# A change to a kernel

A Trainium2 kernel in raw Bass. Each change is traced through the code before it is run; then its result is given, and at the end why.

## The inputs

The reference program's inputs, by name, type and shape:

~~~text
L0_attn_x: float32 [4, 1024, 128]
L0_attn_Wq: float32 [128, 128]
L0_attn_bq: float32 [128]
L0_attn_Wk: float32 [128, 128]
L0_attn_bk: float32 [128]
L0_attn_Wv: float32 [128, 128]
L0_attn_bv: float32 [128]
L0_attn_Wo: float32 [128, 128]
L0_attn_bo: float32 [128]
L0_attn_rel_key: float32 [256, 8]
L0_ffn_w1_w: float32 [512, 128]
L0_ffn_w1_s: float32 [512]
L0_ffn_w2_w: float32 [512, 128]
L0_ffn_w2_s: float32 [512]
L0_ffn_h1_w: float32 [512, 512]
L0_ffn_h1_s: float32 [512]
L0_ffn_h2_w: float32 [512, 512]
L0_ffn_h2_s: float32 [512]
L0_ffn_w3_w: float32 [128, 512]
L0_ffn_w3_s: float32 [128]
~~~

## The kernel

This version passes the check below. Parts that the changes do not touch are left out, as marked.

~~~python
import concourse.bass as bass
from concourse import mybir
from contextlib import ExitStack
F32 = mybir.dt.float32
F32R = mybir.dt.float32r
BF16 = mybir.dt.bfloat16
ALU = mybir.AluOpType
ACT = mybir.ActivationFunctionType
AX = mybir.AxisListType
B, S, E = 4, 1024, 128
HD, H = 8, 16
P = 256
HID = 512
TOK = B * S
BLK = 128
NB = S // BLK
HG = 4
UNITS = B * H // HG
PARTS = 3
ROWS = PARTS * PARTS * HD
KROWS = 96
EPS = 1e-5
SCALE = float(HD) ** -0.5
# ... lines 24 to 29 stand in the diff
    [(2, 2, 2, 0), (3, 3, 2, 2)],
    [(6, 6, 1, 0), (7, 7, 1, 1), (2, 6, 1, 2), (3, 7, 1, 3)],
    [(4, 4, 2, 0), (5, 5, 2, 2)],
    [(0, 5, 2, 0), (0, 3, 1, 2), (4, 7, 1, 3)],
# ... lines 34 to 42 left out
MOVED = {1: 0, 2: 2, 4: 4, NG - 1: 0}
FAR = [2 * i for i in range(8)]
NEAR = [2 * i + 3 for i in range(8)]
EVENW, ODDW = 16, 7
EVENB = 8 * EVENW + 2
TCOLS = 4 * BLK
SLOTS = 3
SCOLS = 2 * TCOLS
PBUFS = 4
UH = 2 * HG
NU = B * H // UH
HPS = HG // 2
# ... lines 55 to 57 left out
QB = UH * NB
RCH = SCOLS // QB
FILL = BLK // RCH
MCH = 2
MASKS = FILL // MCH
BG = H // HG
DROW = B * H * S
FC = 512
NC = S // FC
NT = FC // 128
NZ = 4
# ... lines 69 to 77 stand in the diff
    return isinstance(u, int) and u == 0
def ap(handle, offset, dims):
    return bass.AP(handle, offset, dims)
def wait_alone(eng, sem, value, passed):
    eng.wait_ge(sem, value)
    eng.sem_inc(passed, 1)
# ... lines 84 to 87 left out
def statistics(nc, dve, st, mv, rs, src, chain, at, alone):
# ... lines 89 to 91 left out
    wait_alone(dve, chain, at, alone)
# ... lines 93 to 95 left out
    dve.wait_ge(chain, at + 1)
    nc.vector.tensor_scalar(rs[:, :], mv[:, :, 1], EPS, None, ALU.add).then_inc(chain, 1)
def normalised(nc, dve, ffn, n, which, src):
    at = n * PRE + 6 + 5 * which
    dve.wait_ge(ffn.r_sd, n * 2 + which + 1)
    nc.vector.reciprocal(ffn.rs[:, :], ffn.rs[:, :]).then_inc(ffn.r_dv, 1)
    dve.wait_ge(ffn.r_dv, at)
    for t in range(NB):
        last = nc.vector.tensor_scalar(ffn.y[:, t, :], src[:, t, :], ffn.mv[:, t, 0:1], ffn.rs[:, t:t + 1],
                                       ALU.subtract, ALU.mult)
    last.then_inc(ffn.r_dv, 1)
def attention_ffn(nc, x, Wq, bq, Wk, bk, Wv, bv, Wo, bo, rel, w1, s1, w2, s2, h1, sh1, h2, sh2, w3, s3, out):
    with ExitStack() as ctx:
        ctx.enter_context(nc.allow_non_contiguous_dma(reason="small parameters"))
        build(nc, ctx, x, Wq, bq, Wk, bk, Wv, bv, Wo, bo, rel, w1, s1, w2, s2, h1, sh1, h2, sh2, w3, s3, out)
def build(nc, ctx, x, Wq, bq, Wk, bk, Wv, bv, Wo, bo, rel, w1, s1, w2, s2, h1, sh1, h2, sh2, w3, s3, out):
    def sb(name, shape, dt=F32, where=ctx):
        return where.enter_context(nc.sbuf_tensor(name, shape, dt))
    def ps(name, shape, where=ctx):
        return where.enter_context(nc.psum_tensor(name, shape, F32))
    def sem(name):
        return ctx.enter_context(nc.semaphore(name))
    q_dram = nc.dram_tensor("q_dram", [PARTS, HD, B * H, S], BF16, kind="Internal")
    qr_dram = nc.dram_tensor("qr_dram", [PARTS, HD, B * H, S], BF16, kind="Internal")
    k_dram = nc.dram_tensor("k_dram", [HD, PARTS, B * H, S], BF16, kind="Internal")
# ... lines 121 to 124 left out
    ident = sb("ident", [128, 128])
# ... lines 126 to 129 left out
    s1_c, s2_c, sh1_c, sh2_c = (sb(n, [128, HC]) for n in ("s1_c", "s2_c", "sh1_c", "sh2_c"))
    s3_c = sb("s3_c", [128, 1])
    WEIGHTS = [("w1", w1, HC, E), ("w2", w2, HC, E), ("h1", h1, HC, HID), ("h2", h2, HC, HID), ("w3", w3, 1, HID)]
    a_small = sem("a_small")
    a_wl = [sem(f"a_wl{n}") for n in range(len(WEIGHTS))]
    def load_weight(n):
        nc.sync.dma_start(ffn.nat[n][:, :, :], WEIGHTS[n][1].rearrange("(r p) c -> p r c", p=128)).then_inc(a_wl[n], 16)
    flags = sb("flags", [1, 2], mybir.dt.int32)
    operands = ExitStack()
    q_sb = [sb(f"q_sb{p}", [KROWS, HG * S], BF16, operands) for p in range(2)]
    ffn = First()
    ffn.loaded = a_wl
    rows = ExitStack()
    ffn.y = sb("y", [128, NB, 128], F32, rows)
    ffn.oT = sb("oT", [128, S], F32, rows)
    ffn.x1T_hi = sb("x1T_hi", [128, S], F32R, rows)
    ffn.x1_first = sb("x1_first", [128, NB, 128], F32, rows)
    rows.close()
    sb("y_room", [128, NB, 128], F32, rows)
    ffn.x1T_lo = sb("x1T_lo", [128, S], F32R, rows)
    rows.close()
    q_rows = sb("q_rows", [ROWS, UH * S], BF16, operands)
    k_sb = [sb(f"k_sb{p}", [KROWS, HG * S], BF16, operands) for p in range(2)]
    v_sb = [sb(f"v_sb{p}", [128, NB, HG * 32], F32, operands) for p in range(2)]
    even = ExitStack()
    even_b = sb("even_b", [128, EVENB * BLK], F32, even)
    even.close()
    one = ExitStack()
    wq_sb, wk_sb, wv_sb = (sb(n, [128, 128], F32, one) for n in ("wq_sb", "wk_sb", "wv_sb"))
    rel_n = sb("rel_n", [128, P // 128, HD], F32, one)
    pads = sb("pads", [128, 2, 512], BF16, one)
    rel_s = sb("rel_s", [HD, P], F32, one)
    rel_r = sb("rel_r", [HD, P], F32, one)
    rel_p = sb("rel_p", [HD, PARTS, P], BF16, one)
    x_all = sb("x_all", [128, TOK], F32, one)
    xh = sb("xh", [128, NB, 128], F32, one)
    stats = sb("stats", [128, NB, 6], F32, one)
# ... lines 167 to 180 stand in the diff
    hmask = sb("hmask", [128, 2 * GAP], F32, one)
    hneg = sb("hneg", [128, 2 * GAP], F32, one)
    k_ext = sb("k_ext", [128, 2], F32, one)
    k_sel = sb("k_sel", [128, 2, 2 * GAP], F32, one)
    gap_max = sb("gap_max", [128, B], F32, one)
    gap_one = sb("gap_one", [128, 1], F32, one)
# ... lines 187 to 192 stand in the diff
    q_turned = sb("q_turned", [128, PARTS, S], BF16, one)
# ... lines 194 to 200 stand in the diff
    s_gtr = sem("s_gtr")
    s_gs = sem("s_gs")
    s_gst = sem("s_gst")
    s_gld = sem("s_gld")
# ... lines 205 to 221 left out
    s_rst = sem("s_rst")
# ... lines 223 to 229 left out
    s_vst = sem("s_vst")
    s_every = sem("s_every")
    s_wabs, s_wany = sem("s_wabs"), sem("s_wany")
    s_qst, s_kst, s_mst = sem("s_qst"), sem("s_kst"), sem("s_mst")
# ... lines 234 to 242 left out
    sp = nc.sync
    def load_rows(u, half):
        width = S // 2
        for copy in range(PARTS):
            to = ap(q_rows, copy * (UH * S) + half * width, [[PARTS * UH * S, PARTS * HD], [S, UH], [1, width]])
            sp.dma_start(to, ap(qr_dram, u * (UH * S) + half * width,
                                [[DROW, PARTS * HD], [S, UH], [1, width]])).then_inc(t_qr[half], 16)
    def load_q(u, hg):
# ... lines 251 to 256 stand in the diff
        own = PARTS * HD
        for copy in range(PARTS):
            sp.dma_start(k_sb[hg][copy * own:(copy + 1) * own, :],
                         ap(k_dram, (u * 2 + hg) * (HG * S), [[DROW, own], [1, HG * S]])).then_inc(t_k[hg], 16)
    def turned_view(to, part):
        return to[:, part, :].rearrange("p (r i) -> p r i", i=NB)
    def untouched_view(got, part):
        return got[:, part, :].rearrange("p (i r) -> p r i", i=NB)
    def sync_one(sp):
        def tokens(b):
            sp.dma_start(x_all[:, b * S:(b + 1) * S].rearrange("p (t e) -> p t e", e=E),
                         ap(x.tensor, b * (S * E), [[E, 128], [128 * E, NB], [1, E]])).then_inc(s_xin, 16)
        tokens(0)
        sp.dma_start(rel_n[:, :, :], ap(rel.tensor, 0, [[HD, 128], [128 * HD, P // 128], [1, HD]])).then_inc(s_relt, 16)
        for dst, src in ((wq_sb[:, :], Wq), (wk_sb[:, :], Wk), (wv_sb[:, :], Wv)):
# ... lines 272 to 282 stand in the diff
        sp.wait_ge(s_gst, 32)
        sp.dma_start(g_ext[:, :], ap(gx_dram, 0, [[0, H], [3, HD], [1, 3]])).then_inc(s_gld, 16)
        sp.wait_ge(s_pool, 3)
        sp.dma_start(rel_w[0:ROWS, 0:P], ap(g_dram, 0, [[0, PARTS], [P, HD * PARTS], [1, P]])).then_inc(s_rw, 16)
        sp.dma_start(rel_w[0:ROWS, P:P + BLK],
                     ap(g_dram, 0, [[0, PARTS], [P, HD * PARTS], [1, BLK]])).then_inc(s_rw, 16)
# ... lines 289 to 292 left out
        for p in range(2):
            for rows, dst, which in ((ROWS + MPARTS, q_sb[p], 0), (ROWS, k_sb[p], 1)):
                n = KROWS - rows
                sp.dma_start(ap(dst, rows * (HG * S), [[HG * S, n], [512, HG * S // 512], [1, 512]]),
# ... lines 297 to 307 stand in the diff
        def store(b, to, rows, part, got, done):
            sp.dma_start(ap(to, rows[0] * part + b * (H * S), [[S, H], [rows[1], HD], [1, S]]),
                         got[:, part, :]).then_inc(done, 16)
        def turned(b, part):
            sp.wait_ge(s_turned, b * PARTS + part + 1)
            store(b, qr_dram, (HD * DROW, DROW), part, q_turned, s_rst)
# ... lines 314 to 325 stand in the diff
                store(b, k_dram, (DROW, PARTS * DROW), part, k_parts, s_kst)
                if not last:
                    turned(b, part)
        batches(batch)
        shift(B - 1)
        for part in range(PARTS):
            turned(B - 1, part)
        sp.wait_ge(s_qst, 16 * PARTS * B)
        sp.wait_ge(s_rst, 16 * PARTS * B)
        sp.wait_ge(s_kst, 16 * PARTS * B)
        sp.wait_ge(s_mst, 16 * B)
        sp.wait_ge(s_gap, B + 3)
    def gpsimd_one(pool):
# ... lines 339 to 341 left out
        step(nc.gpsimd.memset(ident[:, :], 0.0), 1)
        step(nc.gpsimd.affine_select(out=ident[:, :], in_=ident[:, :], compare_op=ALU.not_equal, fill=1.0,
                                     base=0, pattern=[[-1, 128]], channel_multiplier=1), 2)
        step(nc.gpsimd.memset(rel_w[64:KROWS, :], 0.0), 3)
        step(nc.gpsimd.memset(hmask[:, :], 1.0), 4)
        step(nc.gpsimd.affine_select(out=hmask[:, :], in_=hmask[:, :], compare_op=ALU.is_ge, fill=0.0,
                                     base=0, pattern=[[0, 2], [-HD, GAP]], channel_multiplier=1), 5)
        step(nc.gpsimd.affine_select(out=hmask[:, :], in_=hmask[:, :], compare_op=ALU.is_ge, fill=0.0,
                                     base=HD - 1, pattern=[[0, 2], [HD, GAP]], channel_multiplier=-1), 6)
        step(nc.gpsimd.memset(hneg[:, :], 0.0), 7)
        step(nc.gpsimd.memset(gap_one[:, :], 0.0), 8)
        nc.gpsimd.memset(pads[:, 0, :], 0.0)
        step(nc.gpsimd.memset(pads[:, 1, :], 1.0), 9)
        for p in range(2):
# ... lines 356 to 361 stand in the diff
                if b > 0 and part == 0:
                    pool.wait_ge(s_rst, 16 * PARTS * b)
                nc.gpsimd.tensor_copy(turned_view(q_turned, part), untouched_view(q_parts, part)).then_inc(s_turned, 1)
            if b == 1:
# ... lines 366 to 372 stand in the diff
        def layernorm(b, first, meanwhile=None):
            tile = lambda t: x_all[:, b * S + t * E:b * S + (t + 1) * E] if isinstance(b, int) \
                else x_all[:, bass.ds(b * S + t * E, E)]
            dve.wait_ge(s_xin, b * 16 + 16)
# ... lines 377 to 384 left out
            nc.vector.tensor_scalar(var_e[:, :], mv[:, :, 1], EPS, None, ALU.add).then_inc(s_ln, 1)
# ... lines 386 to 390 left out
            nc.vector.scalar_tensor_tensor(out=nmr[:, :], in0=mv[:, :, 0], scalar=-1.0, in1=rstd[:, :],
                                           op0=ALU.mult, op1=ALU.mult).then_inc(s_ln, 1)
            dve.wait_ge(s_ln, b * LNS + 5)
            if not first:
                dve.wait_ge(s_tr, b * 2)
            for t in range(NB):
                last = nc.vector.tensor_scalar(xh[:, t, :], tile(t), rstd[:, t:t + 1], nmr[:, t:t + 1],
                                               ALU.mult, ALU.add)
            last.then_inc(s_xh, 1)
        def gap(b):
            dve.wait_ge(s_u, b * 2 + 2)
            nc.vector.tensor_reduce(out=gap_max[GAP:GAP + H, bass.ds(b, 1)], in_=p_tr[GAP:GAP + H, :], op=ALU.max,
                                    axis=AX.X).then_inc(s_gap, 1)
        def shift_rest(b):
            dve.wait_ge(s_mneg, b * 2 + 2)
# ... lines 406 to 416 stand in the diff
        def low_k(b):
            dve.wait_ge(s_mid, b * 2 + 2)
            nc.vector.tensor_tensor(k_parts[:, 2, :], k_rest[:, :], k_parts[:, 1, :], ALU.subtract).then_inc(s_low, 1)
        def batch(b, first, last_batch):
            if not last_batch:
                layernorm(b + 1, False, None if first else lambda: gap(b - 1))
            else:
                gap(b - 1)
            if not first:
# ... lines 426 to 430 left out
            if first:
                dve.wait_ge(s_gld, 16)
            nc.vector.tensor_tensor(k_ext[:, :], k_ext[:, :], g_ext[:, 0:2], ALU.add).then_inc(s_kx, 1)
# ... lines 434 to 436 left out
            if not first:
                dve.wait_ge(s_u, b * 2)
            for e in range(2):
                last = nc.vector.tensor_scalar(k_sel[:, e, :], hmask[:, :], k_ext[:, e:e + 1], None, ALU.mult)
            last.then_inc(s_sel, 1)
            dve.wait_ge(s_qf, b + 1)
            nc.vector.scalar_tensor_tensor(out=own[:, :], in0=kf[:, :], scalar=g_ext[:, 2:3], in1=qf[:, :],
                                           op0=ALU.add, op1=ALU.mult).then_inc(s_own, 1)
# ... lines 445 to 455 left out
        rel_t = p_v[0:HD, 0:P]
# ... lines 457 to 464 left out
        dve.wait_ge(s_gs, 5)
        nc.vector.tensor_tensor(rel_r[:, :], rel_s[:, :], rel_p[:, 0, :], ALU.subtract).then_inc(s_gs, 1)
        dve.wait_ge(s_gs, 6)
        nc.vector.tensor_copy(rel_p[:, 1, :], rel_r[:, :]).then_inc(s_gs, 1)
# ... lines 469 to 475 stand in the diff
        batches(batch)
        dve.wait_ge(s_wabs, CHECKS)
        nc.vector.tensor_scalar(low_max[:, :], low_max[:, :], 0.0, None, ALU.is_gt).then_inc(s_wany, 1)
        gap(B - 1)
# ... lines 480 to 482 left out
        nc.vector.tensor_reduce(out=gap_one[GAP:GAP + H, :], in_=gap_max[GAP:GAP + H, :], op=ALU.max,
# ... lines 484 to 486 left out
        shift_rest(B - 1)
        low_q(B - 1)
        dve.wait_ge(s_gsum, 1)
# ... lines 490 to 495 stand in the diff
                dve.wait_ge(s_low, B * 2 - 1)
            nc.vector.tensor_copy(turned_view(q_turned, part), untouched_view(q_parts, part)).then_inc(s_turned, 1)
        dve.wait_ge(s_gap, B + 3)
        dve.wait_ge(s_low, B * 2)
    def scalar_one(act):
# ... lines 501 to 503 left out
        def transposed(b, first):
            if not first:
# ... lines 506 to 508 left out
                nc.scalar.activation(xT[:, j * 512:(j + 1) * 512], p_tr[:, j * 512:(j + 1) * 512],
                                     ACT.Identity).then_inc(s_xT, 1)
        def low_bits(i):
# ... lines 512 to 519 stand in the diff
        def batch(b, first, last_batch):
            if not first and not last_batch:
                root(b + 1)
            act.wait_ge(s_q, b + 1)
            if not first:
                act.wait_ge(s_rest, b * 2)
                act.wait_ge(s_u, b * 2)
            nc.scalar.activation(qf[:, :], p_q[:, :], ACT.Identity, bias=bq_c[:, 0:1]).then_inc(s_qf, 1)
            act.wait_ge(s_k, b + 1)
# ... lines 529 to 534 stand in the diff
            nc.scalar.activation(q_pos[:, :], qf[:, :], ACT.Relu).then_inc(s_pos, 1)
            if last_batch:
                for c in range(FIRST_BEFORE):
                    copy_act(act, "even", c)
            if not first:
                act.wait_ge(s_turned, b * PARTS)
                act.wait_ge(s_qst, b * (16 * PARTS))
                act.wait_ge(s_kst, b * (16 * PARTS))
            nc.scalar.activation(q_parts[:, 0, :], qf[:, :], ACT.Identity).then_inc(s_hi, 1)
            act.wait_ge(s_kf, b + 1)
            nc.scalar.activation(k_parts[:, 0, :], kf[:, :], ACT.Identity).then_inc(s_hi, 1)
            act.wait_ge(s_rest, b * 2 + 1)
# ... lines 547 to 567 stand in the diff
        act.wait_ge(s_vst, B)
    def tensor_one(pe):
        pe.wait_ge(s_pool, 2)
        def transposes(b, first):
# ... lines 572 to 574 left out
            elif not first:
# ... lines 576 to 578 left out
            for t in range(NB):
                last = nc.tensor.transpose(p_tr[:, t * 128:(t + 1) * 128], xh[:, t, :], ident[:, :])
                if t % 4 == 3:
                    last.then_inc(s_tr, 1)
        def project_qk(b, first):
            pe.wait_ge(s_xT, b * 2 + 2)
            for bank, w, done, left in ((p_q, wq_sb, s_q, s_qf), (p_k, wk_sb, s_k, s_kf)):
                if not first:
# ... lines 587 to 590 left out
                last.then_inc(done, 1)
        def project_v(b, first):
            if not first:
                pe.wait_ge(s_vst, b)
# ... lines 595 to 598 left out
        def bound(b):
# ... lines 600 to 602 left out
            for j in range(2):
                c = slice(j * 512, (j + 1) * 512)
# ... lines 605 to 607 left out
        def batch(b, first, last_batch):
# ... lines 609 to 638 left out
        nc.tensor.matmul(p_tr[0:1, 128:256], low_any[:, :], ident[:, :], start=True, stop=True).then_inc(s_gsum, 1)
# ... lines 640 to 642 left out
        pe.wait_ge(s_vst, B)
    pone.close()
    one.close()
    t_cd = sem("t_cd")
    t_ca = sem("t_ca")
    sync_far, gpsimd_far, tensor_far, vector_far = \
        largest_scores(nc, sem, ident, rel_w, flags, q_sb, q_dram, k_dram, m_dram, r_dram, [(t_ca, FILL)])
    two = ExitStack()
    even = ExitStack()
# ... lines 652 to 667 left out
    t_alone = sem("t_alone")
# ... lines 669 to 672 left out
    t_rel = sem("t_rel")
    t_far = sem("t_far")
    t_near = sem("t_near")
# ... lines 676 to 700 left out
    PARTS_OF = {3: [(0, 0, 1), (1, 0, 1)], 4: [(2, 0, 2)], 5: [(2, 2, 2)]}
# ... lines 702 to 711 left out
        hg, k = divmod(k, per)
# ... lines 713 to 717 left out
    def set_of(m):
        g, hg, _ = step(m * HPS)
        return g, hg
    def entries(u):
        got = []
        for k in range(STEPS):
            got.append(("scores", u * STEPS + k))
            if k in ODD_AT:
                got.append(("odd", u * FILL + ODD_AT[k]))
            if k in EVEN_AT and u < NU - 1:
                got.append(("even", (u + 1) * FILL + EVEN_AT[k]))
            if ffn_at(u, k) is not None:
                got.append(("ffn", ffn_at(u, k)))
        if u == NU - 1:
            got += [("ffn", FFN_AT[k]) for k in range(STEPS, LATEST + 1) if k in FFN_AT]
        return got
    SLOT_OF, BEFORE = {}, {}
    opening = [("even", c) for c in range(FILL)]
    for at, entry in enumerate(opening):
        SLOT_OF[entry] = 1 + at % 2
        BEFORE[entry] = opening[at - 2] if at >= 2 else None
    order = [e for u in range(NU) for e in entries(u)]
    for at, entry in enumerate(order):
        SLOT_OF[entry] = at % SLOTS
# ... lines 742 to 748 stand in the diff
    for at, (kind, c) in enumerate(fills):
        CA[kind, c] = sum(by_act(*e) for e in fills[:at + 1])
        CD[kind, c] = at + 1 - CA[kind, c]
    REL = {e: at + 1 for at, e in enumerate(fills)}
    def freed(eng, entry):
        before = BEFORE[entry]
# ... lines 755 to 770 left out
        else:
            eng.wait_ge(t_cd, CD[before])
    def room_free(eng, m):
        if m >= 2:
            eng.wait_ge(s_turned, PARTS * B)
            eng.wait_ge(s_qst, 16 * PARTS * B)
            eng.wait_ge(s_kst, 16 * PARTS * B)
        if m == 3:
            eng.wait_ge(s_mst, 16 * B)
    def filled(eng, entry):
        eng.wait_ge(t_cd, CD[entry])
        eng.wait_ge(t_ca, CA[entry])
    def fill_views(kind, c, slot):
        r = (c % FILL) * RCH
        got = p_s[slot][:, :].rearrange("p (r h i) -> p h i r", h=UH, i=NB)
        if kind == "odd":
            to = odd_b[:, :].rearrange("p (h i r) -> p h i r", h=UH, i=ODDW)
            return to[:, :, :, r:r + RCH], got[:, :, 1:, :]
        got = p_s[slot][:, :].rearrange("p (r q) -> p q r", q=QB)
        return ap(even_b, NEAR[0] * BLK + r, [[EVENB * BLK, 128], [2 * BLK, QB], [1, RCH]]), got
    def masks(pool, u, m):
        r = m * MCH * RCH
        filled(pool, ("even", u * FILL + (m + 1) * MCH - 1))
        blocks = [[EVENB * BLK, 128], [2 * BLK, QB], [1, MCH * RCH]]
        far, near = (ap(even_b, kind[0] * BLK + r, blocks) for kind in (FAR, NEAR))
        nc.gpsimd.affine_select(out=far, in_=near, compare_op=ALU.is_ge, fill=0.0, base=-1 - r,
                                pattern=[[0, QB], [-1, MCH * RCH]],
                                channel_multiplier=1).then_inc(t_far, 1)
        wait_alone(pool, t_far, u * MASKS + m + 1, t_alone)
        nc.gpsimd.affine_select(out=near, in_=near, compare_op=ALU.is_ge, fill=MASKED, base=r,
                                pattern=[[0, QB], [1, MCH * RCH]],
                                channel_multiplier=-1).then_inc(t_near, 1)
    def widen(pool, u, hg):
        if u > 0:
            pool.wait_ge(t_pv, u * SETS - (1 - hg) * (NG - EVEN))
        at = (u * 2 + hg) * (NB * 32)
        nc.gpsimd.tensor_copy(v_sb[hg][:, :, :].rearrange("p n (h d) -> p n h d", h=HG)[:, :, :, 0:HD],
                              vo_all[:, at:at + NB * 32].rearrange("p (n h d) -> p n h d", n=NB, h=HG)).then_inc(t_v, 1)
    def relative(pe, kind, c):
        entry = (kind, c)
        u = c // FILL
        if kind == "even" and c % (FILL // 2) == 0:
            half = (c % FILL) // (FILL // 2)
            if u == 0 or half == 0:
                pe.wait_ge(t_qr[0], 16 + u * (PARTS * 16))
            else:
                pe.wait_ge(t_qr[1], u * (PARTS * 16))
        freed(pe, entry)
        slot = p_s[SLOT_OF[entry]]
        q = q_rows[:, :].rearrange("k (h r i) -> k r h i", h=UH, i=NB)
        for x in range(RCH):
            r = (c % FILL) * RCH + x
            w0 = BLK - 1 - r if kind == "odd" else P - 1 - r
            last = nc.tensor.matmul(slot[:, x * QB:(x + 1) * QB], rel_w[0:ROWS, w0:w0 + BLK], q[:, r, :, :],
                                    start=True, stop=True)
        last.then_inc(t_rel, 1)
    def copy_act(act, kind, c):
        entry = (kind, c)
        u = c // FILL
# ... lines 830 to 833 left out
        act.wait_ge(t_rel, REL[entry])
        to, got = fill_views(kind, c, SLOT_OF[entry])
        nc.scalar.activation(to, got, ACT.Copy).then_inc(t_ca, 1)
    def sync_two(sp):
        for dst, src in [(wo_sb[:, :], Wo), (bo_b[:, :], ap(bo.tensor, 0, [[0, 128], [1, 128]])),
                         (s3_c[:, :], s3.rearrange("(p a) -> p a", a=1))] + \
                [(d[:, :], ap(v.tensor, 0, [[1, 128], [128, HC]]))
                 for d, v in ((s1_c, s1), (s2_c, s2), (sh1_c, sh1), (sh2_c, sh2))]:
            sp.dma_start(dst, src).then_inc(a_small, 16)
        for u in range(1, NU):
            for half in range(2):
                sp.wait_ge(t_rel, REL["odd", (u - 1) * FILL + (half + 1) * (FILL // 2) - 1])
                load_rows(u, half)
            for hg in range(2):
# ... lines 848 to 853 stand in the diff
        for w in range(4):
            load_weight(w)
        sp.wait_ge(ffn.w, 1)
        load_weight(4)
    def gpsimd_two(pool):
        for u in range(1, NU):
            for m in range(MASKS):
# ... lines 861 to 863 left out
        pool.wait_ge(t_rel, REL["odd", NU * FILL - 1])
        pool.wait_ge(t_o, B)
        nc.gpsimd.tensor_copy(ffn.y[:, :, :].rearrange("p n (g d) -> p n g d", g=BG),
                              vo_all[:, 0:NB * 128].rearrange("p (g n d) -> p n g d", g=BG, n=NB)).then_inc(ffn.r_oc, 1)
        pool.wait_ge(ffn.r_dv, 7)
        pool.wait_ge(ffn.r_x, 16)
        nc.gpsimd.tensor_tensor(ffn.x1_first[:, :, :], ffn.x1_first[:, :, :], ffn.y[:, :, :], ALU.add).then_inc(ffn.r_x1, 1)
    def tensor_two(pe):
        def scores(u, k):
            g, hg, hp = step(k)
            entry = ("scores", u * STEPS + k)
            if k in (0, EVEN * HPS):
                pe.wait_ge(t_k[hg], (u + 1) * (PARTS * 16))
                pe.wait_ge(t_q[hg], (u + 1) * 32)
            freed(pe, entry)
            slot = p_s[SLOT_OF[entry]]
            for x in range(2):
                h = hp * 2 + x
                for j, i, n, col in PIECES[g]:
                    c = x * TCOLS + col * BLK
                    at = h * S + i * BLK
                    last = nc.tensor.matmul(slot[:, c:c + n * BLK],
                                            k_sb[hg][:, h * S + j * BLK:h * S + (j + 1) * BLK],
                                            ap(q_sb[hg], at, [[HG * S, KROWS], [2 * BLK, n], [1, BLK]]),
                                            start=True, stop=True)
            last.then_inc(t_s, 1)
        def values(u, m):
# ... lines 891 to 905 left out
            for j, i, blocks, col in PIECES[g]:
                at = (i % 2) * TCOLS + (i // 2) * BLK
# ... lines 908 to 914 left out
        def outputs(u, hg):
            pe.wait_ge(t_acc, u * 2 + hg + 1)
            for n in range(NB):
                at = (n % 2) * TCOLS + (n // 2) * BLK
# ... lines 919 to 925 left out
        def prepare(i):
# ... lines 927 to 941 left out
            elif i == HIDDEN:
                pe.wait_ge(ffn.r_dv, PRE)
                for t in range(NB):
                    last = nc.tensor.transpose(slot[:, t * 128:(t + 1) * 128], ffn.y[:, t, :], ident[:, :])
                last.then_inc(ffn.r_xtr, NC)
            else:
                c = 0
                for w, k0, nk in PARTS_OF[i]:
                    pe.wait_ge(a_wl[w], 16)
                    for k in range(k0, k0 + nk):
                        for r in range(WEIGHTS[w][2]):
                            last = nc.tensor.transpose(slot[:, c:c + 128], ffn.nat[w][:, r, k * 128:(k + 1) * 128],
                                                       ident[:, :])
                            c += 128
                last.then_inc(ffn.w, 1)
        for u in range(NU):
            for k in range(STEPS):
                scores(u, k)
                if k in ODD_AT:
                    relative(pe, "odd", u * FILL + ODD_AT[k])
                if k in EVEN_AT and u < NU - 1:
                    relative(pe, "even", (u + 1) * FILL + EVEN_AT[k])
# ... lines 964 to 972 left out
    def vector_two(dve):
        def even_term(h, pos, dims):
            return ap(even_b, (h * EVENW + pos) * BLK, [[EVENB * BLK, 128], [EVENW * BLK, 2]] + dims)
# ... lines 976 to 979 left out
        def add(u, k):
            g, hg, hp = step(k)
            h = hg * HG + hp * 2
            n = u * STEPS + k
            slot = SLOT_OF["scores", n]
            if not BIASED[g]:
                return
            if k == HPS:
                dve.wait_ge(t_near, (u + 1) * MASKS)
            if k == ESTEPS + 2 * HPS:
                filled(dve, ("odd", u * FILL + FILL - 1))
            dve.wait_ge(t_s, n + 1)
            if g in MOVED:
                m = n // HPS
                if hp == 0 and m < PBUFS:
                    room_free(dve, m)
# ... lines 996 to 999 left out
                last = nc.vector.tensor_tensor(probs[m % PBUFS][:, hp * 2:hp * 2 + 2, :], columns(slot, 0, run), term,
                                               ALU.add)
            elif g < EVEN:
                run = [[2 * BLK, 2], [1, BLK]]
                cols = columns(slot, 0, [[BLK, 2], [1, BLK]])
                last = nc.vector.tensor_tensor(cols, cols, even_term(h, NEAR[6], run), ALU.add)
            else:
                run = [[1, 3 * BLK]]
                cols = columns(slot, 0, run)
                last = nc.vector.tensor_tensor(cols, cols, odd_term(h, 4, run), ALU.add)
            last.then_inc(t_add, 1)
        def copy_fill(kind, c):
            entry = (kind, c)
            u = c // FILL
# ... lines 1014 to 1017 left out
            dve.wait_ge(t_rel, REL[entry])
            to, got = fill_views(kind, c, SLOT_OF[entry])
            nc.vector.tensor_copy(to, got).then_inc(t_cd, 1)
        def sum_up(u, hg):
            dve.wait_ge(t_pv, u * SETS + (2 * EVEN + (hg + 1) * (NG - EVEN)))
            nc.vector.tensor_tensor(o_acc[:, hg, BLK:S], o_acc[:, hg, BLK:S], p_o[:, BLK:S],
                                    ALU.add).then_inc(t_acc, 1)
        def normalise(u, hg):
            done = u * 2 + hg + 1
            dve.wait_ge(t_otr, done)
            o_t = p_o[:, :].rearrange("p (q d) -> p q d", d=32)
            nc.vector.reciprocal(o_rcp[:, :], o_t[:, :, HD]).then_inc(t_rcp, 1)
            dve.wait_ge(t_rcp, done)
            dst = vo_all[:, (done - 1) * (HG * NB * HD):done * (HG * NB * HD)]
            nc.vector.tensor_tensor(dst.rearrange("p (q d) -> p q d", d=HD), o_t[:, :, 0:HD],
                                    o_rcp[:, :].unsqueeze(2).broadcast_to([128, HG * NB, HD]),
                                    ALU.mult).then_inc(t_o, 1)
# ... lines 1035 to 1039 left out
        def split(i):
# ... lines 1041 to 1046 left out
            c, at = 0, made(i) - len(PARTS_OF[i])
            for w, k0, nk in PARTS_OF[i]:
                n = nk * WEIGHTS[w][2] * 128
                at += 1
                dve.wait_ge(ffn.hi, at)
# ... lines 1052 to 1055 left out
        def first_y():
            dve.wait_ge(ffn.r_y, NC)
            slot = p_s[SLOT_OF["ffn", PROJECT]]
            nc.vector.tensor_tensor(ffn.y[:, :, :], slot[:, :].rearrange("p (t e) -> p t e", e=E),
                                    bo_b[:, :].unsqueeze(1).broadcast_to([128, NB, 128]), ALU.add).then_inc(ffn.r_dv, NC)
# ... lines 1061 to 1069 left out
        def first(k):
# ... lines 1071 to 1089 left out
    def scalar_two(act):
        def exps(u, k):
# ... lines 1092 to 1102 left out
            got = to if step(k)[0] in MOVED else p_s[SLOT_OF["scores", n]][:, :]
            nc.scalar.activation(to, got, ACT.Exp, scale=SCALE).then_inc(t_exp, 1)
        def keep(u, hg):
            if u == 0 and hg == 0:
                act.wait_ge(s_rst, 16 * PARTS * B)
# ... lines 1108 to 1150 left out
    sync_three, gpsimd_three, tensor_three, scalar_three, vector_three = \
        stage3(nc, sb, ps, sem, ident, vo_all, x, out, WEIGHTS, ffn, flags, wo_sb, bo_b, s1_c, s2_c, sh1_c, sh2_c, s3_c)
    with nc.Block() as block:
        @block.sync
        def _(sp):
# ... lines 1156 to 1160 left out
        def _(pool):
# ... lines 1162 to 1166 left out
        def _(pe):
# ... lines 1168 to 1172 left out
        def _(dve):
# ... lines 1174 to 1178 left out
        def _(act):
# ... lines 1180 to 1182 left out
def largest_scores(nc, sem, ident, rel_w, flags, q_sb, q_dram, k_dram, m_dram, r_dram, chunks_copied):
    W = 4 * BLK
    got = ExitStack()
    got.enter_context(nc.sbuf_tensor("chunks_room", [128, EVENB * BLK], F32))
# ... lines 1187 to 1211 left out
    def sync_far(sp):
        def head(g, first):
            if not first:
                sp.wait_ge(e_part, g * EPARTS)
            sp.dma_start(q_h[:, :], ap(q_dram, g * S, [[DROW, PARTS * HD], [0, PARTS], [1, S]])).then_inc(e_load, 16)
            sp.dma_start(k_h[:, :], ap(k_dram, g * S, [[0, PARTS], [DROW, PARTS * HD], [1, S]])).then_inc(e_load, 16)
# ... lines 1218 to 1223 left out
        with sp.If(taken(sp)):
# ... lines 1225 to 1227 left out
            for hg in range(2):
                sp.dma_start(q_sb[hg][ROWS:ROWS + MPARTS, :],
                             ap(m_dram, hg * (HG * S), [[DROW, MPARTS], [1, HG * S]])).then_inc(e_back, 16)
            sp.wait_ge(e_back, 32)
    def gpsimd_far(pool):
        def head(g, first):
            wait_alone(pool, e_skew, g * 32 + 32, e_alone)
            nc.gpsimd.affine_select(out=skewed[:, :, :], in_=skewed[:, :, :], compare_op=ALU.is_ge, fill=MASKED,
                                    base=2 * BLK, pattern=[[0, NB], [-1, 3 * BLK]], channel_multiplier=1).then_inc(e_mask, 1)
        with pool.If(taken(pool)):
            turns(pool, HEADS, head)
    def tensor_far(pe):
        def head(g, first):
# ... lines 1241 to 1257 left out
            nc.tensor.transpose(p_w[0][0:NB, 0, 0:BLK], neg_max[:, :], ident[:, :]).then_inc(e_tr, 1)
# ... lines 1259 to 1263 left out
    def vector_far(dve):
        def head(g, first):
# ... lines 1266 to 1272 left out
            for i in range(NB):
                step = g * (2 * NB) + i * 2
                tile = p_w[i % 4][:, :, :].rearrange("p t w -> p (t w)")
                near = min(3, i + 1)
                end = (i + 1) * BLK
                dve.wait_ge(e_score, g * NB + i + 1)
                nc.vector.tensor_tensor(tile[:, end - near * BLK:end], tile[:, end - near * BLK:end],
                                        skewed[:, i, (3 - near) * BLK:3 * BLK], ALU.add).then_inc(e_max, 1)
# ... lines 1281 to 1299 left out
def stage3(nc, sb, ps, sem, ident, vo_all, x, out, WEIGHTS, ffn, flags, wo_sb, bo_b, s1_c, s2_c, sh1_c, sh2_c, s3_c):
# ... lines 1301 to 1332 left out
    def layers(n):
        got = [(n, 1, 0), (n, 1, 1), (n, 2, 0), (n, 2, 1)]
# ... lines 1335 to 1340 left out
    Z = {t: i + 1 for i, t in enumerate(TILES)}
    SILU, GATE = (0, 0), (0, 1)
    HID = ((1, False), (2, False))
# ... lines 1344 to 1351 left out
    def bank_free(eng, tile):
        at = Z[tile] - 1 - NZ
        if at < 0:
            return
        before = TILES[at]
        if before in GHI:
            eng.wait_ge(f_ghi, GHI[before])
        elif before in OUTS:
            eng.wait_ge(w_zT, OUTS[before])
        elif before in GATED:
# ... lines 1362 to 1374 left out
    def later(g):
        w, k = LATER[g]
        cols = slice(k, k + 1) if w == 3 else slice(0, HC)
        return ([whi, wlo][x][w][:, cols, :].rearrange("p k c -> p (k c)") for x in range(2))
    def sync_three(sp):
        def tokens(n):
            sp.dma_start(x1_rows(n), ap(x.tensor, n * (S * E), [[E, 128], [128 * E, NB], [1, E]])).then_inc(r_x, 16)
# ... lines 1382 to 1394 left out
    def gpsimd_three(pool):
        def gather(n):
            pool.wait_ge(r_otr, n * NC)
            nc.gpsimd.tensor_copy(o_cur[:, :, :].rearrange("p n (g d) -> p n g d", g=BG), heads_of(n)).then_inc(ffn.r_oc, 1)
        def add_x(n):
            pool.wait_ge(r_dv, n * PRE + 7)
            pool.wait_ge(r_x, n * 16 + 16)
            nc.gpsimd.tensor_tensor(x1_rows(n), x1_rows(n), y[:, :, :], ALU.add).then_inc(r_x1, 1)
        def add_x1(n):
            pool.wait_ge(w_dv, n * POST + POST)
            nc.gpsimd.tensor_tensor(res[n % 2][:, :, :], res[n % 2][:, :, :], x1_rows(n), ALU.add).then_inc(w_sum, 1)
        def split(n, k):
            for o in range(HC):
                at = gate(n, k, o)
                pool.wait_ge(f_mul, at)
# ... lines 1410 to 1412 left out
                pool.wait_ge(f_hi, at)
# ... lines 1414 to 1428 left out
    def tensor_three(pe):
# ... lines 1430 to 1433 left out
        def weight(g):
# ... lines 1435 to 1438 left out
            for t in range(NT):
                got = ffn.nat[w][:, t, k * 128:(k + 1) * 128] if w == 3 else ffn.nat[w][:, 0, t * 128:(t + 1) * 128]
# ... lines 1441 to 1467 left out
        def layer(n, l, k, low_parts):
# ... lines 1469 to 1471 left out
            else:
                if l == 1:
                    pe.wait_ge(f_lo0, gate(n, k, HC - 1))
                else:
                    pe.wait_ge(f_lo, hid(n, l - 1, k, HC - 1))
                hi, lo = ([t[k][(l + 1) % 2][:, j, :] for j in range(HC)] for t in (hid_hi, hid_lo))
            for tile in layer_tiles(n, l, k):
# ... lines 1479 to 1481 left out
                cols = slice(o * 128, (o + 1) * 128)
# ... lines 1483 to 1533 left out
    def scalar_three(act):
# ... lines 1535 to 1546 left out
        def pre_hi(n):
            if n > 0:
                act.wait_ge(f_z, Z[n - 1, 0, 1, 1, HC - 1])
# ... lines 1550 to 1552 left out
        def weight_hi(g):
            act.wait_ge(ffn.w, EARLY + g + 1)
            hi, _ = later(g)
            nc.scalar.activation(hi, p_post[g % NC][:, :], ACT.Copy).then_inc(ffn.hi, 1)
        def silus(n, k):
            for tile in layer_tiles(n, 0, k):
# ... lines 1559 to 1564 left out
                nc.scalar.activation(act_f[k][:, o, :], bank(tile)[:, :], ACT.Silu,
                                     scale=s1_c[:, o:o + 1]).then_inc(f_act, 1)
                if n == 0 and o % 2 == 1:
                    weight_hi(2 * k + o // 2)
        def gelus(n, l, k):
            for tile in layer_tiles(n, l, k):
# ... lines 1571 to 1577 left out
                nc.scalar.activation(act_f[k][:, o, :], bank(tile)[:, :], ACT.Gelu, scale=sc).then_inc(f_act, 1)
                nc.scalar.activation(hid_hi[k][l % 2][:, o, :], bank(tile)[:, :], ACT.Gelu, scale=sc).then_inc(f_ghi, 1)
        def outputs(n, k):
# ... lines 1581 to 1584 left out
            nc.scalar.activation(zT[:, k * FC:(k + 1) * FC], bank(tile)[:, :], ACT.Copy,
                                 scale=s3_c[:, 0:1]).then_inc(w_zT, 1)
# ... lines 1587 to 1612 left out
    def vector_three(dve):
        def pre_y(n):
            if n > 0:
                dve.wait_ge(r_xtr, n * NC)
            for k in range(NC):
                dve.wait_ge(r_y, n * NC + k + 1)
                nc.vector.tensor_tensor(y[:, k * NT:(k + 1) * NT, :], p_pre[k][:, :].rearrange("p (t e) -> p t e", e=E),
                                        bo_b[:, :].unsqueeze(1).broadcast_to([128, NT, 128]), ALU.add).then_inc(r_dv, 1)
# ... lines 1621 to 1653 left out
        def gated(n, k):
            for o in range(HC):
# ... lines 1656 to 1658 left out
                nc.vector.scalar_tensor_tensor(out=act_f[k][:, o, :], in0=bank(tile)[:, :],
                                               scalar=s2_c[:, o:o + 1], in1=act_f[k][:, o, :],
                                               op0=ALU.mult, op1=ALU.mult).then_inc(f_mul, 1)
# ... lines 1662 to 1696 left out
        nc.vector.tensor_tensor(res[(B - 1) % 2][:, :, :], res[(B - 1) % 2][:, :, :], x1_rows(B - 1), ALU.add).then_inc(w_last, 1)
# ... lines 1698 to 1716 left out
~~~

## The check

Each version is built for the chip and then run in the instruction-level simulator with its race detector on. The run must end, and the outputs must be finite and agree with the reference within bounds. A version can fail by a data race, a semaphore race, a deadlock, NaN or inf, wrong values, a read of memory that it has not written, or a refusal by the build. The simulator fills memory that was never written with NaN and refuses most reads of bytes that still belong to an earlier tile.

## Change 1, to the kernel above

~~~diff
--- before.py
+++ after.py
@@ -24,6 +24,7 @@
 LIMIT = 60.0 / SCALE
 GAP = 32
 MASKED = -1.0e30
+UNCAPPED = 3.0e38
 PIECES = [
     [(0, 4, 2, 0), (1, 5, 2, 2)],
     [(0, 0, 2, 0), (1, 1, 2, 2)],
@@ -69,9 +70,10 @@
 HC = HID // 128
 PRE, POST = 12, 5
 MPARTS = 2
-EVEN_REST = 912
+EVEN_REST = 144
 STORED_ROOM = 4360
 FIRST_BEFORE = 4
+FIRST_ACT = 6
 class First:
     pass
 def is_first(u):
@@ -167,14 +169,15 @@
     mv = sb("mv", [128, NB, 2], F32, one)
     var_e, std, rstd, nmr = (sb(n, [128, NB], F32, one) for n in ("var_e", "std", "rstd", "nmr"))
     xT = sb("xT", [128, S], F32, one)
-    CHECKS = 3
+    CHECKS = 2
+    CHECKED = (HC * E * 2 + HC * HID * 2 + HID) // CHECKS
     every = sb("every", [128, HC * E * 2 + HC * HID * 2 + HID], F32, one)
-    low_part = sb("low_part", [128, HC * HID], F32, one)
+    low_part = sb("low_part", [128, CHECKED], F32, one)
     sb("even_rest", [128, EVEN_REST], F32, one)
     qf, kf, q_rest, k_rest = (sb(n, [128, S], F32, one) for n in ("qf", "kf", "q_rest", "k_rest"))
     q_pos = sb("q_pos", [128, S], F32, one)
     own = sb("own", [128, S], F32, one)
-    bv_b = sb("bv_b", [128, NB, 128], F32, one)
+    bv_b = sb("bv_b", [128, 128], F32, one)
     bq_c, bk_c, r0_c, kb_c = (sb(n, [128, 1], F32, one) for n in ("bq_c", "bk_c", "r0_c", "kb_c"))
     gx = sb("gx", [HD, 3], F32, one)
     g_ext = sb("g_ext", [128, 3], F32, one)
@@ -187,6 +190,8 @@
     gap_any = sb("gap_any", [128, 1], F32, one)
     low_max = sb("low_max", [128, CHECKS], F32, one)
     low_any = sb("low_any", [128, 1], F32, one)
+    exp_warm = sb("exp_warm", [128, 1], F32, one)
+    far_keep, near_cap = (sb(n, [128, MCH * RCH], F32, one) for n in ("far_keep", "near_cap"))
     sb("stored_room", [128, STORED_ROOM], F32, one)
     q_parts, k_parts = (sb(n, [128, PARTS, S], BF16, one) for n in ("q_parts", "k_parts"))
     m_parts = sb("m_parts", [H, MPARTS, S], BF16, one)
@@ -194,7 +199,8 @@
     pone = ExitStack()
     p_tr, p_q, p_k, p_v = (ps(n, [128, S], pone) for n in ("p_tr", "p_q", "p_k", "p_v"))
     s_alone = sem("s_alone")
-    s_par = sem("s_par")
+    s_par, s_bv = sem("s_par"), sem("s_bv")
+    s_last = sem("s_last")
     s_wts = sem("s_wts")
     s_relt = sem("s_relt")
     s_pads = sem("s_pads")
@@ -251,6 +257,8 @@
         at = (u * 2 + hg) * (HG * S)
         sp.dma_start(q_sb[hg][0:ROWS, :], ap(q_dram, at,
                      [[DROW, PARTS * HD], [0, PARTS], [1, HG * S]])).then_inc(t_q[hg], 16)
+    def load_m(u, hg):
+        at = (u * 2 + hg) * (HG * S)
         sp.dma_start(q_sb[hg][ROWS:ROWS + MPARTS, :], ap(m_dram, at,
                      [[DROW, MPARTS], [1, HG * S]])).then_inc(t_q[hg], 16)
     def load_k(u, hg):
@@ -272,11 +280,11 @@
             sp.dma_start(dst, src).then_inc(s_wts, 16)
         for dst, src in ((bq_c[:, :], bq.rearrange("(p a) -> p a", a=1)),
                          (bk_c[:, :], bk.rearrange("(p a) -> p a", a=1)),
-                         (r0_c[:, :], ap(rel.tensor, 0, [[0, H], [1, HD], [1, 1]])),
-                         (bv_b[:, :, :], ap(bv.tensor, 0, [[0, 128], [0, NB], [1, 128]]))):
+                         (r0_c[:, :], ap(rel.tensor, 0, [[0, H], [1, HD], [1, 1]]))):
             sp.dma_start(dst, src).then_inc(s_par, 16)
         sp.wait_ge(s_xin, 16)
         tokens(1)
+        sp.dma_start(bv_b[:, :], ap(bv.tensor, 0, [[0, 128], [1, 128]])).then_inc(s_bv, 16)
         sp.wait_ge(s_gs, 9)
         sp.dma_start(g_dram.ap(), rel_p[:, :, :]).then_inc(s_gst, 16)
         sp.dma_start(gx_dram.ap(), gx[:, :]).then_inc(s_gst, 16)
@@ -297,11 +305,6 @@
                              ap(pads, which * 512, [[2 * 512, n], [0, HG * S // 512], [1, 512]])).then_inc(s_pads, 16)
         sp.wait_ge(s_pads, 16 * 4)
         sp.wait_ge(s_rw, 32)
-        c = 0
-        for _, w, rows, cols in WEIGHTS:
-            sp.dma_start(every[:, c:c + rows * cols].rearrange("p (r c) -> p r c", r=rows),
-                         w.rearrange("(r p) c -> p r c", p=128)).then_inc(s_every, 16)
-            c += rows * cols
         def shift(b):
             sp.wait_ge(s_mr, b + 1)
             sp.dma_start(ap(m_dram, b * (H * S), [[S, H], [DROW, MPARTS], [1, S]]), m_parts[:, :, :]).then_inc(s_mst, 16)
@@ -314,12 +317,22 @@
         def batch(b, first, last):
             if b == 2:
                 sp.wait_ge(s_mst, 16)
+                for hg in range(2):
+                    load_m(0, hg)
+            if not first:
+                shift(b - 1)
+            if b == 1:
+                for done in (s_qst, s_kst, s_rst):
+                    sp.wait_ge(done, 16 * PARTS)
                 sp.dma_start(q_rows[:, :], ap(qr_dram, 0, [[DROW, PARTS * HD], [0, PARTS], [1, UH * S]])).then_inc(t_qr[0], 16)
                 for hg in range(2):
                     load_k(0, hg)
                     load_q(0, hg)
-            if not first:
-                shift(b - 1)
+                c = 0
+                for _, w, rows, cols in WEIGHTS:
+                    sp.dma_start(every[:, c:c + rows * cols].rearrange("p (r c) -> p r c", r=rows),
+                                 w.rearrange("(r p) c -> p r c", p=128)).then_inc(s_every, 16)
+                    c += rows * cols
             for part, made in enumerate((s_hi, s_mid, s_low)):
                 sp.wait_ge(made, b * 2 + 2)
                 store(b, q_dram, (HD * DROW, DROW), part, q_parts, s_qst)
@@ -356,6 +369,14 @@
             pad = v_sb[p][:, :, :].rearrange("p n (h d) -> p n h d", h=HG)
             step(nc.gpsimd.memset(pad[:, :, :, HD:32], 0.0), 10 + 2 * p)
             step(nc.gpsimd.memset(pad[:, :, :, HD:HD + 1], 1.0), 11 + 2 * p)
+        r = FIRST_ACT * RCH
+        nc.gpsimd.memset(far_keep[:, :], 1.0).then_inc(s_last, 1)
+        nc.gpsimd.memset(near_cap[:, :], UNCAPPED).then_inc(s_last, 1)
+        pool.wait_ge(s_last, 2)
+        nc.gpsimd.affine_select(out=far_keep[:, :], in_=far_keep[:, :], compare_op=ALU.is_ge, fill=0.0, base=-1 - r,
+                                pattern=[[-1, MCH * RCH]], channel_multiplier=1).then_inc(s_last, 1)
+        nc.gpsimd.affine_select(out=near_cap[:, :], in_=near_cap[:, :], compare_op=ALU.is_ge, fill=MASKED, base=r,
+                                pattern=[[1, MCH * RCH]], channel_multiplier=-1).then_inc(s_last, 1)
         for b in range(B - 1):
             for part, made in enumerate((s_hi, s_mid, s_low)):
                 pool.wait_ge(made, b * 2 + 1)
@@ -366,7 +387,7 @@
                 pool.wait_ge(s_vst, 1)
                 for hg in range(2):
                     widen(pool, 0, hg)
-        for m in range(MASKS):
+        for m in range(FIRST_ACT // MCH):
             masks(pool, 0, m)
         pool.wait_ge(s_gap, B + 3)
     def vector_one(dve):
@@ -406,11 +427,14 @@
             nc.vector.scalar_tensor_tensor(out=m_parts[:, 1, :], in0=p_tr[0:H, :], scalar=-1.0, in1=m_parts[:, 0, :],
                                            op0=ALU.mult, op1=ALU.subtract).then_inc(s_mr, 1)
         def biased_v(b):
+            if b == 0:
+                dve.wait_ge(s_bv, 16)
             dve.wait_ge(s_v, b + 1)
             to = vo_all[:, b * (NB * 128):(b + 1) * (NB * 128)]
             nc.vector.tensor_tensor(to.rearrange("p (g n x) -> p g n x", g=BG, n=NB),
                                     p_v[:, :].rearrange("p (n g x) -> p g n x", n=NB, g=BG),
-                                    bv_b[:, :, :].rearrange("p n (g x) -> p g n x", g=BG), ALU.add).then_inc(s_vst, 1)
+                                    bv_b[:, :].rearrange("p (g x) -> p g x", g=BG).unsqueeze(2).broadcast_to([128, BG, NB, 128 // BG]),
+                                    ALU.add).then_inc(s_vst, 1)
         def low_q(b):
             dve.wait_ge(s_mid, b * 2 + 1)
             nc.vector.tensor_tensor(q_parts[:, 2, :], q_rest[:, :], q_parts[:, 1, :], ALU.subtract).then_inc(s_low, 1)
@@ -469,7 +493,7 @@
         dve.wait_ge(s_gs, 7)
         nc.vector.tensor_tensor(rel_p[:, 2, :], rel_r[:, :], rel_p[:, 1, :], ALU.subtract).then_inc(s_gs, 1)
         nc.vector.tensor_copy(gx[:, 2:3], rel_s[:, P - 1:P]).then_inc(s_gs, 1)
-        dve.wait_ge(s_par, 4 * 16)
+        dve.wait_ge(s_par, 3 * 16)
         nc.vector.tensor_tensor(kb_c[:, :], bk_c[:, :], r0_c[:, :], ALU.add).then_inc(s_gs, 1)
         dve.wait_ge(s_pool, 8)
         nc.vector.tensor_scalar(hneg[:, GAP:GAP + H], hmask[:, GAP:GAP + H], -1.0, None, ALU.mult).then_inc(s_gs, 1)
@@ -490,6 +514,16 @@
         nc.vector.tensor_reduce(out=flags[:, :], in_=p_tr[0:1, 0:256].rearrange("p (f c) -> p f c", f=2), op=ALU.max,
                                 axis=AX.X).then_inc(s_gap, 1)
         low_k(B - 1)
+        dve.wait_ge(s_last, 4)
+        for c in range(FIRST_ACT, FILL):
+            dve.wait_ge(t_rel, REL["even", c])
+            near, got = fill_views("even", c, SLOT_OF["even", c])
+            far = ap(even_b, FAR[0] * BLK + c * RCH, [[EVENB * BLK, 128], [2 * BLK, QB], [1, RCH]])
+            kept = slice((c - FIRST_ACT) * RCH, (c - FIRST_ACT + 1) * RCH)
+            keep, cap = (t[:, kept].unsqueeze(1).broadcast_to([128, QB, RCH]) for t in (far_keep, near_cap))
+            nc.vector.tensor_tensor(far, got, keep, ALU.mult).then_inc((t_far, t_near)[c - FIRST_ACT], 1)
+            nc.vector.tensor_tensor(near, got, cap, ALU.min).then_inc(t_cd, 1)
+        dve.wait_ge(t_cd, FILL - FIRST_ACT)
         dve.wait_ge(s_rst, 16 * PARTS * (B - 1))
         for part in range(PARTS):
             if part == 2:
@@ -512,8 +546,7 @@
             act.wait_ge(s_every, 16 * len(WEIGHTS))
             if i > 0:
                 act.wait_ge(s_wabs, i)
-            n = every.shape[1]
-            c = slice(i * (HC * HID), min((i + 1) * (HC * HID), n))
+            c = slice(i * CHECKED, (i + 1) * CHECKED)
             low = every[:, c].bitcast(mybir.dt.uint16).rearrange("p (c two) -> p c two", two=2)[:, :, 0]
             nc.scalar.activation(low_part[:, 0:c.stop - c.start], low, ACT.Copy,
                                  accum_out=low_max[:, i:i + 1]).then_inc(s_wabs, 1)
@@ -529,6 +562,8 @@
             nc.scalar.activation(kf[:, :], p_k[:, :], ACT.Identity, bias=kb_c[:, 0:1]).then_inc(s_kf, 1)
             if first:
                 root(1)
+            if b == 2:
+                low_bits(0)
             if not last_batch:
                 transposed(b + 1, False)
             act.wait_ge(s_qf, b + 1)
@@ -547,21 +582,21 @@
             nc.scalar.activation(q_parts[:, 1, :], q_rest[:, :], ACT.Identity).then_inc(s_mid, 1)
             act.wait_ge(s_rest, b * 2 + 2)
             nc.scalar.activation(k_parts[:, 1, :], k_rest[:, :], ACT.Identity).then_inc(s_mid, 1)
+            if b == 2:
+                low_bits(1)
             if not first:
                 act.wait_ge(s_mst, b * 16)
             for j in range(2):
                 act.wait_ge(s_u, b * 2 + j + 1)
                 nc.scalar.activation(m_parts[:, 0, j * 512:(j + 1) * 512], p_tr[0:H, j * 512:(j + 1) * 512],
                                      ACT.Identity, scale=-1.0).then_inc(s_mneg, 1)
-            if first:
-                for i in range(CHECKS):
-                    low_bits(i)
             if last_batch:
-                for c in range(FIRST_BEFORE, FILL):
+                for c in range(FIRST_BEFORE, FIRST_ACT):
                     copy_act(act, "even", c)
+                nc.scalar.activation(exp_warm[:, :], ident[:, 0:1], ACT.Exp, scale=0.0)
         root(0)
         transposed(0, True)
-        act.wait_ge(s_par, 4 * 16)
+        act.wait_ge(s_par, 3 * 16)
         act.wait_ge(s_gs, 10)
         batches(batch)
         act.wait_ge(s_low, B * 2)
@@ -742,7 +777,7 @@
         BEFORE[entry] = order[at - SLOTS] if at >= SLOTS else (None, opening[-2], opening[-1])[at]
     def by_act(kind, c):
         if (kind, c) in opening:
-            return True
+            return c < FIRST_ACT
         return c % FILL in (ACT_ODD if kind == "odd" else ACT_EVEN).values()
     fills = opening + [e for e in order if e[0] in ("odd", "even")]
     CD, CA = {}, {}
@@ -848,6 +883,7 @@
                 sp.wait_ge(t_s, u * STEPS - (1 - hg) * (NG - EVEN) * HPS)
                 load_k(u, hg)
                 load_q(u, hg)
+                load_m(u, hg)
         sp.wait_ge(t_rel, REL["odd", NU * FILL - 1])
         sp.dma_start(ffn.x1_first[:, :, :], ap(x.tensor, 0, [[E, 128], [128 * E, NB], [1, E]])).then_inc(ffn.r_x, 16)
         sp.wait_ge(t_add, added((NU - 1) * STEPS + ESTEPS))
~~~

### Trace

1. Hunks in diff order.
- New constants `UNCAPPED`, `FIRST_ACT = 6`; `EVEN_REST` goes from 912 to 144.
- `low_part` becomes [128, CHECKED], with `CHECKS = 2`; `bv_b` shrinks to [128, 128].
- New buffers are `exp_warm`, `far_keep` and `near_cap`; new semaphores are `s_bv` and `s_last`.
- `load_m` is split from `load_q`. The `bv_b` load moves to `s_bv`. The `every` loads and unit 0 operand loads move to SP batch 1, and `load_m(0, hg)` to batch 2.
- Pool builds the two masks and runs `masks(pool, 0, m)` for three m instead of four.
- Vector broadcasts `bv_b`, waits 3 * 16 on `s_par`, and copies even chunks 6 and 7 with increments on `t_far`, `t_near` and `t_cd`.
- Scalar runs `low_bits` in batch 2, copies chunks 4 and 5, and warms Exp.
- `by_act` returns `c < FIRST_ACT` for the opening. `sync_two` gains `load_m`.

2. Does the overlay of `even_b` still end where it must? CHECKED = (1024 + 4096 + 512) / 2 = 2816 words. `low_part` grows from 2048 by 768 words and `EVEN_REST` drops by 768. From `wq_sb` the words are 384 + 16 + 512 + 512 + 384 + 4096 + 1024 + 48 + 16 + 32 + 1024 + 5632 + 2816 + 144 = 16640. `even_b` is 130 * 128 = 16640. The overlay is exact.

3. Do the two checks cover `every`? The slices are 0:2816 and 2816:5632, which is the full width, and each fits `low_part`. Scalar waits `s_every` 80, from five loads of 16. `low_bits(1)` waits `s_wabs` 1 before it rewrites `low_part`. In batch 3 `copy_act` then writes over this area. Before it, `act.wait_ge(s_qf, b + 1)` waits on a Scalar increment issued after `low_bits(1)`, and ScalarE is a strict FIFO. Vector waits `s_wabs` CHECKS = 2 before it reads `low_max`. Closed.

4. Do the moved SP loads have their data and can SP get through? In batch 1, `shift(0)` is issued, then SP waits 48 on `s_qst`, `s_kst` and `s_rst`. All nine stores of batch 0 were issued in batch 0, so 48 is reachable and means exactly those. Unit 0 is heads 0 to 7 of batch 0, hence stored. In batch 2 `s_mst` 16 can only be `shift(0)`, because `shift(1)` is issued after. `t_q[hg]` gets 16 at batch 1 and 16 at batch 2, which makes the 32 that `scores` waits on. Later units issue both, another 32 each. Scalar in batch 2 waits on `every`, issued by SP in batch 1 with no need of Scalar's batch 2. No cycle appears.

5. Is `bv_b` legal and written first? Its load raises `s_bv` to 16 and `biased_v(0)` waits for it. The view [128, g, x] is widened to [128, BG, NB, 32], matching `to` and `p_v`. Only `p_v` is in PSUM. `s_par` now has three loads, and both waits say 3 * 16.

6. Who writes `far_keep` and `near_cap`? Pool memsets both, waits `s_last` 2, and selects both to reach 4. Vector waits for 4. With MCH * RCH = 32 columns, c = 6 takes 0:16 and c = 7 takes 16:32. The base at r = 96 matches `masks` for m = 3. Multiply by 0 or 1 and minimum with -1e30 or 3e38 give the masked values for finite scores. Each `tensor_tensor` has one PSUM operand, which VectorE may have. Closed.

7. Do the opening counts agree? CA is 1 to 6 for c = 0 to 5 and stays 6; CD is 1 for c = 6 and 2 for c = 7. Vector's near writes raise `t_cd` twice, and `dve.wait_ge(t_cd, FILL - FIRST_ACT)` is 2. Slot counts agree. One consumer is not updated: `largest_scores(..., [(t_ca, FILL)])` still names 8 on `t_ca`, while the opening now gives 6. The body of that wait is left out, so whether it sits inside the `If` is not shown. If it waits as named in the far branch, it could stall there, since later Scalar copies come only after the branch.

8. Which increments can meet Pool's waits on `t_far`? In `masks`, Pool issues `far` with `.then_inc(t_far, 1)`, then `wait_alone(pool, t_far, u * MASKS + m + 1, t_alone)`: values 1, 2, 3 for u = 0. Vector now also does `.then_inc((t_far, t_near)[c - FIRST_ACT], 1)`, so c = 6 raises the same `t_far`. What holds Vector's increment after Pool's wait for 3? Vector's waits in front are `s_last` 4 and `t_rel` REL["even", 6] = 7.
- `s_last` is raised by Pool before its batch loop, far before `masks`.
- `t_rel` 7 comes from TensorE after chunk 6 finds its slot free. Slot 1 was last held by chunk 4, which Scalar copied at `t_ca` 5.
- The Vector waits before it (`s_gsum` and `s_mid` among them) name nothing that `masks` produces.

9. Run it by hand. Pool m = 0 and m = 1 complete, `t_far` = 2. Scalar copies chunk 5, `t_ca` = 6, and Pool issues the far select of m = 2. Meanwhile chunk 6 is in PSUM and Vector writes its far part: `t_far` = 3. Pool's wait for 3 passes while its own third select may still read `near`. The next instruction overwrites `near` in place. The Trainium skill's GPSIMD Engine Reference says consecutive Pool instructions are not a barrier between the cores and that ordering comes from a completion semaphore; this wait was that order. On another schedule Pool's own increment arrives first. So a wait for 3 can be met by different increments, with nothing ordering Vector's against it. If Pool is still further behind, even the wait for 2 can be met this way.

10. Does `t_near` have the same trouble? Its total is 3 from Pool and 1 from Vector, so `t_near >= 4` needs all of them. That wait alone is sound. Total `t_far` is 4 too, matching unit 1's waits from 5 on. The total is right; only the intermediate waits in unit 0 are not.

11. Space placement: `bv_b` loses 896 words and the new small buffers add far less, so `q_parts` and the rest move down while `STORED_ROOM` stays. The stage-two layout is left out, so whether `q_parts` now meets an unguarded `probs` buffer cannot be settled.

12. Weighing. The mixed increments on `t_far` are in printed lines, lie on the ordinary path, and exist whatever the timing of one run. The `t_ca` count of 8 and the moved buffers come later and rest on lines left out. The forecast is a semaphore race at Pool's wait on `t_far` in `masks(pool, 0, 2)`; a data race on `even_b` near blocks is its direct consequence and the next likeliest report.

Verdict before the run: it fails with a semaphore race (chance of passing: 8 in 100).

### Result

The version failed with a semaphore race.

~~~text
SemaphoreRace: DVE (I-10031) increments semaphore 180:t_far from 3 to 4 and is not ordered after Pool (I-469)'s wait for it >= 1, which can be met by Pool (I-467) (incremented it to 1) and also by this update: on hardware the wait may pass after either.
~~~

## Trying a fix

Steps 8 and 9: DVE's 3-to-4 update of `t_far` is ordered after neither Pool's wait for 1 nor the Pool increment it counted. Waiting for Pool's third `t_near` orders Vector's updates after all three waits. Step 7's stale `(t_ca, FILL)` needs 6 plus `t_cd` 2.

~~~diff
--- before.py
+++ after.py
@@ -516,4 +516,5 @@
         low_k(B - 1)
         dve.wait_ge(s_last, 4)
+        dve.wait_ge(t_near, FIRST_ACT // MCH)
         for c in range(FIRST_ACT, FILL):
             dve.wait_ge(t_rel, REL["even", c])
@@ -682,5 +683,6 @@
     t_ca = sem("t_ca")
     sync_far, gpsimd_far, tensor_far, vector_far = \
-        largest_scores(nc, sem, ident, rel_w, flags, q_sb, q_dram, k_dram, m_dram, r_dram, [(t_ca, FILL)])
+        largest_scores(nc, sem, ident, rel_w, flags, q_sb, q_dram, k_dram, m_dram, r_dram,
+                       [(t_ca, FIRST_ACT), (t_cd, FILL - FIRST_ACT)])
     two = ExitStack()
     even = ExitStack()
~~~

Pool's third near select follows its wait for `t_far` 3, so Vector's increments come after waits 1 to 3, and both totals stay 4. Pool's three masks need only `t_ca` 2, 4 and 6, from Scalar copies that do not need Vector's later work, so no cycle appears. The copied-chunk list now names reachable counts, 6 and 2. The left-out loop over that list and the moved buffers remain the main risk. Chance of passing: 77 in 100.

The patched version failed with a data race.

~~~text
RaceCondition: Single-core race (core 0)
WRITE(probs1) without proper synchronization with prior op READ(q_parts) that updates s_qst to 160, but this WRITE only waited on s_qst >= 144. The prior op is SDMA packets on HWDGE queue of SP (qSPDynamicHW) engines 0,1,2,3,4,5,6,7,8,9,10,11,12,13,14,15 (#67 on engine 0).
Prior Instruction I-154 :  SP DMACopy wait:S[s_hi]>=8 out=[dt.bfloat16@q_dram_set+49152:[[1024, 16], [65536, 8], [1, 1024]]] in=[dt.bfloat16@q_parts_set:[[3072, 128], [1, 1], [1, 1024]]] queue=qSPDynamicHW mode=Copy oob_is_err=True cce_op=AluOpType.bypass single_packet=False ant_dge_precooked=False  update:S[s_qst]+=16
[cut]
~~~

### A second try, on top of the first

The semaphore race is gone; a fault it hid shows, the one step 11 left open. The message (cut before its writer) says a write to `probs1` waited for `s_qst` 144, while a batch 3 store still reads `q_parts` and raises `s_qst` to 160. `room_free` waits for 16 * 3 * 4 = 192 only for `m >= 2`, so `probs1` must stay clear of `q_parts`. In the change `bv_b` loses 896 words; `exp_warm`, `far_keep` and `near_cap` add 8 (likely padded to 32 bytes) + 32 + 32 = 72; the other pair cancels. Everything behind `STORED_ROOM` thus sank by 824 words. The repair must restore that distance: 4360 + 824 = 5184. Room there keeps every later buffer at its guarded place; a wait for `m == 1` would leave `m_parts` and `q_turned` displaced.

~~~diff
--- before.py
+++ after.py
@@ -72,5 +72,5 @@
 MPARTS = 2
 EVEN_REST = 144
-STORED_ROOM = 4360
+STORED_ROOM = 5184
 FIRST_BEFORE = 4
 FIRST_ACT = 6
~~~

From `even_b`'s start, `q_parts` returns to word 28520, its place before the change, and `m_parts`, `k_parts` and `q_turned` follow, so the waits in `room_free` guard what they guarded before and the space total is unchanged. The count assumes padding to 32 bytes; without it the place is 8 words low. The small buffers still sit 896 words lower, possibly under a stage-two buffer, and a later race there could yet show. Chance of passing: 79 in 100.

The patched version passed the check.

The runs confirm both faults: the first patch ended the report on `t_far`, and `STORED_ROOM` at 5184 ended the one on `q_parts`. The patched version was not run on a chip. Waiting for `t_near` 3 orders more than needed, since by the rule below `t_far` 3 would do (not run). Either wait holds Vector's two chunks behind Pool's first two masks and third far select; `t_near` 3 adds only the third near select. The `largest_scores` counts rest on left-out lines, the padding was assumed, and the place of `probs1` is not printed; the counts hunk was not tested alone.

## Why change 1 failed

An increment that a wait did not count is safe when it is ordered after the wait or after the increments that the wait counted. Before the change the printed increments of `t_far` were Pool's alone, and Pool issues each after its wait for the one before.

The second rule is of space: a buffer reused without a wait must not overlap one whose reads may still be open. By the last two runs, the layout before the change had kept `q_parts` clear of `probs1`.

On a chip the wait may pass early, but it separates two Pool selects over the same 128 partitions from partition 0. The GPSIMD page has each core start the next instruction only after its share of the last, so the printed uses look unharmed (not run).

The trace in hindsight. The forecast was right; step 8 decided it by asking what holds Vector's increment behind Pool's waits. Step 12 puts the fault at "Pool's wait on `t_far` in `masks(pool, 0, 2)`"; the message names the wait for >= 1, in `masks(pool, 0, 0)`. Step 9 reached only 3 and 2. Its "this wait was that order" overreads the page, whose hazard needs a different core's partitions; both selects split alike. Step 12's data race as "direct consequence" is therefore unsupported by that page.

Step 11's doubt proved right: with the first fault gone, a run stopped on `q_parts` and `probs1`, and the patched version passes with the room restored. Step 7's doubt about `[(t_ca, FILL)]`, 8 against 6, rests on left-out lines. The patched version names 6 and 2, but no run shows that the old count would have failed, so it remains open.

To carry over. When work counted by one engine is partly moved to another, check every wait on the shared semaphore, from its lowest value: if a wait does not count the new engine's increment, and that increment is ordered neither after the wait nor after the increments that the wait counts, order it after one of the two, or give that engine its own count and lower the later targets. When buffers shrink, recount where every later buffer lands and which waits guard that place.
